# A change to a kernel

A Trainium2 kernel in Tile. Each change is traced through the code before it is run; then its result is given, and at the end why.

## The kernel

This version passes the check below. Parts that the changes do not touch are left out, as marked.

~~~python
from contextlib import ExitStack
import concourse.bass as bass
import concourse.tile as tile
from concourse import mybir
from concourse.masks import make_identity
from concourse._compat import with_exitstack
F32 = mybir.dt.float32
I32 = mybir.dt.int32
BF16 = mybir.dt.bfloat16
AF = mybir.ActivationFunctionType
ALU = mybir.AluOpType
AX = mybir.AxisListType
P = 128
H = 16
DH = 8
HG = 4
NG = H // HG
GB = 4
EPS = 1e-5
NEG = -(2.0 ** 100)
LAG = 4
TILE = 256
LATER = (6, 7, 8, 11, 12, 13, 15)
NORM = 2
SPLIT_2 = 14
AHEAD = 3
WARM = (28, 8, 2)
SPLIT = 11
# ... lines 29 to 44 left out
):
    nc = tc.nc
    B, S, D = x.shape
    S2 = ctxT.shape[2]
    E, _, F = w1.shape
    NFC = F // P
    DX = D + 2
    NGRP = B // GB
    T = GB * S
    const = ctx.enter_context(tc.tile_pool(name="const", bufs=1))
    xs = [const.tile([P, GB, D], F32, tag=f"xs{g}", name=f"xs{g}") for g in range(NGRP)]
    def load_x(g, b=0, n=GB):
        nc.sync.dma_start(
            xs[g][:, b : b + n, :],
            x[g * GB + b : g * GB + b + n].rearrange("b t d -> t b d"),
        )
    def load(src, shape, name, tile=None):
        t = const.tile(shape, F32, tag=name, name=name) if tile is None else tile
        nc.scalar.dma_start(t, src)
        return t
    ones_f = const.tile([P, P], F32, tag="ones_f", name="ones_f")
    tri = const.tile([P, P], F32, tag="tri", name="tri")
    def by_dim(w):
        t = const.tile([P, D], F32, tag="by_dim", name="by_dim", bufs=4)
        nc.vector.tensor_copy(
            t.rearrange("p (c d r) -> p c r d", r=HG, d=DH),
            w.rearrange("p (c r d) -> p c r d", r=HG, d=DH),
        )
        return t
    load_x(0)
    wq_s, wk_s = load(wqT, [P, D], "wq_s", ones_f), load(wkT, [P, D], "wk_s", tri)
# ... lines 76 to 80 left out
    W = {}
    wpg = const.tile([P, D + E], F32, tag="wpg", name="wpg")
    loading = []
    def later(src, shape, name, tile=None):
        t = W[name] = const.tile(shape, F32, tag=name, name=name) if tile is None else tile
        loading.append(lambda: nc.sync.dma_start(t, src))
    hp = ctx.enter_context(tc.tile_pool(name="hp", bufs=1))
    once = hp.tile([P, T], F32, tag="x3T", name="once").rearrange("p (n d) -> p n d", d=D)
# ... lines 89 to 92 left out
    for w, n in ((bq, "bq_s"), (bk, "bk_s")):
        t = W[n] = const.tile([P, 1], F32, tag=n, name=n)
        for c in range(NG):
            loading.append(lambda t=t, w=w, c=c: nc.sync.dma_start(
                t[32 * c : 32 * c + 32],
                w.rearrange("(c r d o) -> c d r o", r=HG, d=DH, o=1)[c],
            ))
    later(bv.rearrange("(p o) -> p o", o=1), [P, 1], "bv_s")
    later(bo.partition_broadcast(P), [P, D], "bo_s")
    later(sim, None, "sim_s", once[:E, 3, :])
    later(temperature.partition_broadcast(E), [E, 1], "tmp_s")
    loading.append(lambda: nc.sync.dma_start(wpg[:, 0:D], wpT))
    def finish_weights():
        nc.vector.tensor_scalar(W["bq_s"], W["bq_s"], float(DH) ** -0.5, None, ALU.mult)
        W["cq_s"], W["ck_s"] = by_dim(W["cq_s"]), by_dim(W["ck_s"])
        t = work.tile([P, P], F32, tag="bvb", name="bvb", bufs=1)
        nc.vector.tensor_copy(t, W["bv_s"].to_broadcast([P, P]))
        yield
        pb = ps_m.tile([P, D], F32, tag="mm", name="pb")
        nc.tensor.matmul(pb, t, W["co_s"], start=True, stop=True)
        yield
        nc.vector.tensor_tensor(W["bo_s"], pb, W["bo_s"], ALU.add)
    WF = 2 * F
    WB = WF + NFC
    WE = WB + D
    we_s = const.tile([P, E, WE], F32, tag="we_s", name="we_s")
# ... lines 119 to 133 left out
    def load_experts():
        for e in range(E):
            yield from load_expert(e)
            yield
        rows.spare()
    gap = const.tile([P, 1], F32, tag="gap", name="gap")
    half_s = const.tile([P, GB], F32, tag="half_s", name="half_s")
    nc.gpsimd.memset(half_s, -0.5)
    ident = const.tile([P, P], F32, tag="ident", name="ident")
    make_identity(nc, ident)
    ident_b = const.tile([P, P], BF16, tag="ident_b", name="ident_b")
    iom = const.tile([P, E], F32, tag="iom", name="iom")
    low = const.tile([P, E, E], F32, tag="low", name="low")
    tid = const.tile([P, 72], F32, tag="tid", name="tid")
    zero = const.tile([P, TILE // P, DX], F32, tag="zero", name="zero")
    tok = const.tile([P, B], F32, tag="tok", name="tok")
    turns = const.tile([1, 4 * E], F32, tag="turns", name="turns")
    def constants():
        ioi = const.tile([P, E], I32, tag="ioi", name="ioi")
        nc.gpsimd.iota(ioi, pattern=[[1, E]], base=-E, channel_multiplier=0)
        nc.gpsimd.tensor_copy(iom, ioi)
        nc.gpsimd.memset(ones_f, 1.0)
        nc.gpsimd.affine_select(
            out=tri, in_=ones_f, compare_op=ALU.is_ge, fill=0.0, base=-1,
            pattern=[[1, P]], channel_multiplier=-1,
        )
        nc.gpsimd.affine_select(
            out=low, in_=ones_f[:, : E * E].rearrange("p (e f) -> p e f", f=E),
            compare_op=ALU.is_ge, fill=0.0, base=0, pattern=[[1, E], [-1, E]],
            channel_multiplier=0,
        )
        tii = work.tile([P, P], I32, tag="bvb", name="tii", bufs=1)[:, :72]
        nc.gpsimd.iota(tii, pattern=[[1, 72]], base=0, channel_multiplier=0)
        nc.gpsimd.tensor_copy(tid, tii)
        nc.gpsimd.tensor_scalar(rows.base, tid[:, :E], float(rows.step), None, ALU.mult)
        tki = work.tile([P, P], I32, tag="bvb", name="tki", bufs=1)[:, :B]
        nc.gpsimd.iota(tki, pattern=[[2 * S, B]], base=0, channel_multiplier=2)
        nc.gpsimd.tensor_copy(tok, tki)
        nc.vector.memset(turns, float(WE))
        nc.vector.memset(turns[:, E - 1 :: E], -float((E - 1) * WE))
        nc.vector.memset(turns[:, 4 * E - 1 :], 0.0)
        nc.vector.memset(zero, 0.0)
        nc.vector.memset(zero[:, :, D : D + 1], float(4 * B * S))
    stat = const.tile([P, B, 2], F32, tag="stat", name="stat")
    rstd = const.tile([P, B], F32, tag="rstd", name="rstd")
    shift = const.tile([P, B], F32, tag="shift", name="shift")
    work = ctx.enter_context(tc.tile_pool(name="work", bufs=2))
    def stats(i):
        g, b = divmod(i, GB)
        st = work.tile([P, nc.vector.BN_STATS_DIM], F32, tag="st", name="st", bufs=4)
        nc.vector.bn_stats(st, xs[g][:, b, :])
        nc.vector.bn_aggr(stat[:, i, :], st)
    def inverse_root(r, v):
        t = work.tile([P, GB], F32, tag="newton", name="newton")[: v.shape[0], : v.shape[1]]
        nc.gpsimd.tensor_tensor(r, v, half_s[: v.shape[0], : v.shape[1]], ALU.pow)
        nc.gpsimd.tensor_tensor(t, r, r, ALU.mult)
        nc.gpsimd.tensor_tensor(t, t, v, ALU.mult)
        nc.gpsimd.tensor_scalar(t, t, -0.5, 1.5, ALU.mult, ALU.add)
        return nc.gpsimd.tensor_tensor(r, r, t, ALU.mult)
    def root(g):
        at = slice(g * GB, (g + 1) * GB)
        v = work.tile([P, GB], F32, tag="var", name="var")
        nc.gpsimd.tensor_scalar(v, stat[:, at, 1], EPS, None, ALU.add)
        inverse_root(rstd[:, at], v)
        nc.gpsimd.tensor_tensor(shift[:, at], stat[:, at, 0], rstd[:, at], ALU.mult)
        return nc.gpsimd.tensor_scalar(shift[:, at], shift[:, at], -1.0, None, ALU.mult)
    def normalised(v, g, b, tag="xn", bufs=2, width=D):
        if b == 0:
            v["xn"] = work.tile([P, GB, width], F32, tag=tag, name=tag, bufs=bufs)
        i = g * GB + b
        nc.scalar.activation(
            v["xn"][:, b, 0:D], xs[g][:, b, :], AF.Identity,
            bias=shift[:, i : i + 1], scale=rstd[:, i : i + 1],
        )
    def add_row(g, row):
        nc.gpsimd.tensor_tensor(
            xs[g], xs[g], row.unsqueeze(1).to_broadcast([P, GB, D]), ALU.add
        )
    def transposed(psum, src, dst):
        tp = psum.tile([P, GB, P], F32, tag="mm", name="tp")
        for b in range(GB):
            nc.tensor.transpose(tp[:, b, :], src[:, b, 0:D], ident)
        nc.scalar.copy(dst, tp.rearrange("p b t -> p (b t)"))
    ps_m = ctx.enter_context(tc.tile_pool(name="ps_m", bufs=2, space=bass.MemoryType.PSUM))
    big = ctx.enter_context(tc.tile_pool(name="big", bufs=1, space=bass.MemoryType.DRAM))
    slot = const.tile([P, B, 2], I32, tag="slot", name="slot")
    class Rows:
        def __init__(self):
# ... lines 222 to 224 left out
            self.more = 2 * SPLIT_2 * T // TILE + E - 1
            self.tiles = 2 * n // TILE + E - 1
            self.most = n // TILE
            assert n % TILE == 0 and self.tiles <= 72 and 2 * SPLIT * T % TILE == 0
            self.step = n + TILE
            size = E * self.step + (E - 1) * TILE
            self.x = big.tile([size, DX], F32, tag="xr", name="xr")
            self.y = big.tile([2 * n, D], F32, tag="yr", name="yr")
            self.base = const.tile([P, E], F32, tag="base", name="base")
            self.seen, self.counts = None, {}
            self.row, self.wat, self.results, self.loads = {}, {}, [], []
        def spare(self):
            n = TILE // P
            i = nc.sync.dma_start(
                self.x[E * self.step :, :].rearrange("(n p h) d -> p n (h d)", p=P, h=n),
                zero.rearrange("p h d -> p (h d)").unsqueeze(1).to_broadcast([P, E - 1, n * DX]),
            )
            apart(i.ins, "x")
    rows = Rows()
    def gate_weights():
        sq = work.tile([P, P], F32, tag="bvb", name="bvb", bufs=1)[:E, :D]
        sn = work.tile([E, 1], F32, tag="sn", name="sn", bufs=1)
        rn = work.tile([E, 1], F32, tag="rn", name="rn", bufs=1)
# ... lines 248 to 255 left out
        pt = ps_m.tile([P, E], F32, tag="mm", name="pt")
        nc.tensor.transpose(pt, sq, ident[:E, :E])
        snT = work.tile([P, E], F32, tag="snT", name="snT", bufs=1)
        yield
        nc.vector.tensor_copy(snT, pt)
        yield
        pg = ps_m.tile([P, E], F32, tag="mm", name="pg")
# ... lines 263 to 265 left out
    def route(g):
        v = {}
        at = slice(g * GB, (g + 1) * GB)
        full = [P, GB, E]
        def over_e(t):
            return t.unsqueeze(2).to_broadcast(full)
        def tiny(name, shape=(P, GB, E)):
            return hp.tile(list(shape), F32, tag=name, name=name)
        def norm(b):
            normalised(v, g, b, "x3", 3, DX)
        def trans():
            v["xT"] = hp.tile([P, T], F32, tag="x3T", name="x3T")
            transposed(ps_m, v["xn"], v["xT"])
        def project(h):
            if h == 0:
                v["ssq"], v["raw"] = tiny("ssq", (P, GB)), tiny("raw")
            pp = ps_m.tile([P, 2, D + E], F32, tag="mm", name="pp")
# ... lines 283 to 293 left out
            if h == 1:
                nc.gpsimd.tensor_scalar(v["ssq"], v["ssq"], 1e-24, None, ALU.max)
                v["rn"] = tiny("rnorm", (P, GB))
                inverse_root(v["rn"], v["ssq"])
                return "apart"
        ioe = iom.unsqueeze(1).to_broadcast(full)
        def largest(n):
            if n == 0:
                v["gate"] = tiny("gate")
                nc.vector.tensor_tensor(v["gate"], v["raw"], over_e(v["rn"]), ALU.mult)
                left = v["gate"]
            else:
                left = tiny("rest")
                nc.vector.scalar_tensor_tensor(
                    left.rearrange("p b e -> p (b e)"),
                    v["h", 0].rearrange("p b e -> p (b e)"), -3.0e38,
                    v["gate"].rearrange("p b e -> p (b e)"), ALU.mult, ALU.add,
                )
            m = v["v", n] = tiny(f"v{n}", (P, GB))
            nc.vector.tensor_reduce(m, left, AX.X, ALU.max)
            h = v["h", n] = tiny(f"h{n}")
            nc.vector.tensor_tensor(h, left, over_e(m), ALU.is_equal)
            nc.vector.tensor_tensor(h, h, ioe, ALU.mult)
            first = v["first", n] = tiny(f"first{n}", (P, GB))
            nc.vector.tensor_reduce(first, h, AX.X, ALU.min)
            nc.vector.tensor_tensor(h, over_e(first), ioe, ALU.is_equal)
        def count():
# ... lines 321 to 338 left out
            rows.counts[g] = rows.seen
            return "apart"
        def place():
            pr = ps_m.tile([P, GB * E], F32, tag="mm", name="pr")
# ... lines 343 to 356 left out
            for k in range(2):
                at_k = tiny(f"at{k}")
                nc.vector.tensor_tensor(at_k, row, v["h", k], ALU.mult)
                f = tiny(f"f{k}", (P, GB))
                nc.vector.tensor_reduce(f, at_k, AX.X, ALU.add)
                nc.vector.tensor_copy(slot[:, at, k], f)
            nc.vector.tensor_copy(v["xn"][:, :, D], tok[:, at])
            nc.vector.tensor_copy(v["xn"][:, :, D + 1], p0)
            v["tail"] = hp.tile([P, GB, 2], F32, tag="tail1", name="tail1", bufs=2)
            nc.vector.tensor_scalar(v["tail"][:, :, 0], tok[:, at], 1.0, None, ALU.add)
            nc.vector.tensor_tensor(v["tail"][:, :, 1], v["e"], p0, ALU.mult)
            sending.extend(
# ... lines 369 to 371 left out
        def scatter(b, k, behind):
# ... lines 373 to 383 left out
            if g >= SPLIT:
                apart(i.ins, "x late")
        return [lambda b=b: norm(b) for b in range(GB)], [
            trans, lambda: project(0), lambda: project(1), lambda: largest(0),
            lambda: largest(1), count, place,
        ]
    def table(late):
        M = rows.most
        lo, hi = (rows.early, rows.tiles) if late else (0, rows.early)
        rounds = 4 if late else 1
        R = rounds * E
        K = rows.row[late] = hp.tile([1, hi - lo], I32, tag=f"row{late}", name="row", bufs=1)
        W = rows.wat[late] = hp.tile([1, hi - lo], I32, tag=f"wat{late}", name="wat", bufs=1)
        v = {}
        def tiny(name, shape):
            v[name] = hp.tile(list(shape), F32, tag=name, name=name, bufs=1)
            return v[name]
        def counts(name, seen):
            pn = ps_m.tile([P, E], F32, tag="mm", name="pn")
            nc.tensor.matmul(pn, ones_f, seen, start=True, stop=True)
            nc.vector.tensor_copy(tiny(name, (1, E)), pn[:1])
        def tiles(name, n, less):
            t = tiny("few", (1, E))
            nc.vector.tensor_scalar(t, v[n], -float(less), None, ALU.add)
            over = tiny("past", (1, 408))[:, : E * M].rearrange("p (e m) -> p e m", m=M)
            nc.vector.tensor_tensor(
                over, t.unsqueeze(2).to_broadcast([1, E, M]),
                v["need"].unsqueeze(1).to_broadcast([1, E, M]), ALU.is_gt,
            )
            nc.vector.tensor_reduce(tiny(name, (1, E)), over, AX.X, ALU.add)
        def begin():
            counts("some", rows.counts[SPLIT - 1])
            nc.vector.tensor_scalar(
                tiny("need", (1, M)), tid[:1, :M], float(TILE), None, ALU.mult
            )
            if late:
                counts("more", rows.counts[SPLIT_2 - 1])
                counts("every", rows.seen)
        def full():
            tiles("t0", "some", TILE - 1)
        def begun():
            tiles("t1", "some", 0)
        def more():
            tiles("t2", "more", 0)
        def every():
            tiles("t3", "every", 0)
        def tails():
            tail = hp.tile([1, E], I32, tag="tail", name="tail", bufs=1)
# ... lines 432 to 434 left out
            def tail_zeros(e):
                r = nc.sync.value_load(
                    tail[0:1, e : e + 1], min_val=e * rows.step,
                    max_val=e * rows.step + B * S,
                )
                i = nc.sync.dma_start(
                    rows.x[bass.ds(r, TILE), :].rearrange("(p h) d -> p h d", p=P), zero
                )
                apart(i.ins, "x")
# ... lines 444 to 460 left out
        def begins():
            n, end = v["n"], v["end"]
            at = tiny("at", (1, R + 1))
            a = at[:, :R].rearrange("p (r e) -> p r e", e=E)
            nc.vector.tensor_tensor(a, n, end, ALU.subtract)
            for r in range(1, rounds):
                nc.vector.tensor_tensor(a[:, r, :], a[:, r, :], v[f"t{r - 1}"], ALU.add)
            nc.vector.tensor_scalar(at[:, R:], end[:, rounds - 1, E - 1 :], -1.0, None, ALU.mult)
            nc.vector.tensor_scalar(at, at, float(TILE), None, ALU.mult)
            nc.vector.tensor_tensor(
                a, a, rows.base[:1].unsqueeze(1).to_broadcast([1, rounds, E]), ALU.add
            )
            nc.vector.tensor_scalar(at[:, R:], at[:, R:], float(E * rows.step), None, ALU.add)
            nc.vector.tensor_tensor(
                tiny("go", (1, R)), at[:, 1:], at[:, :R], ALU.subtract
            )
        def past(i, k):
            m = k - i
            v["past"] = tiny("past", (1, 408))[:, : m * R].rearrange("p (m r) -> p m r", r=R)
            nc.vector.tensor_tensor(
                v["past"], tid[:1, i:k].unsqueeze(2).to_broadcast([1, m, R]),
                v["end"].rearrange("p r e -> p (r e)").unsqueeze(1).to_broadcast([1, m, R]),
                ALU.is_ge,
            )
# ... lines 485 to 498 left out
        for i in range(lo, hi, 12 if late else hi):
# ... lines 500 to 504 left out
            ]
        return steps
    newest, sending, clearing, gathered, ready = [None], [], [], [], [0]
    spots = []
    def apart(inst, group):
        tc.declare_no_dep(inst, group=group, reason="rows of their own")
        tc.add_to_no_dep_group(group, inst)
    def attention(beside):
        jobs = [(cross, g) for cross in (False, True) for g in range(NGRP)]
        NB = len(jobs) * GB
        def pool(stack, name, bufs, space=None, **more):
            more.update({} if space is None else {"space": space})
            return stack.enter_context(tc.tile_pool(name=name, bufs=bufs, **more))
        PSUM = bass.MemoryType.PSUM
        gone = ExitStack()
        keep = (len(jobs) - 1) % 3
        grp = pool(ctx, "grp", 2)
        unit = pool(ctx, "unit", 8)
        ps_t = pool(ctx, "ps_t", 2, PSUM)
        ps_o = pool(ctx, "ps_o", 1, PSUM)
        kept = pool(ctx, "kept", 1)
        heads = pool(gone, "heads", 1)
        ps_s = pool(gone, "ps_s", 3, PSUM)
        def home(n):
            return kept if n == keep else heads
        vms = [
            home(n).tile([P, GB * NG, HG // 2, 48], F32, tag=f"vm{n}", name=f"vm{n}")
            for n in range(3)
        ]
        last = kept.tile([P, NG], F32, tag="last", name="last")
        nc.gpsimd.memset(last, 1.0)
        for sign in (1, -1):
            nc.gpsimd.affine_select(
                out=last, in_=last, compare_op=ALU.is_ge, fill=0.0, base=-31 * sign,
                pattern=[[-32 * sign, NG]], channel_multiplier=sign,
            )
        one = kept.tile([P, 1], F32, tag="one", name="one")
        qhs, khs = (
            [
                home(n).tile([P, HG, GB, S], F32, tag=f"{name}{n}", name=f"{name}{n}")
                for n in range(3)
            ]
            for name in ("qh", "kh")
        )
        def clean(n):
            nc.scalar.copy(
                khs[n].rearrange("p r b t -> p (r b t)"), one.to_broadcast([P, HG * GB * S])
            )
        def clear(n, engine):
            engine.memset(qhs[n], 0.0)
            engine.memset(vms[n], 0.0)
            engine.memset(vms[n][:, :, :, DH :: 32], 1.0)
        for t in (qhs[keep], khs[keep], vms[keep]):
            t = t.rearrange("p a b c -> p (a b c)")
            spots.extend(
                t[:, i : i + 4 * D].rearrange("p (b k d) -> p b k d", k=2, d=D)
                for i in range(0, t.shape[-1], 4 * D)
            )
        G = [dict() for _ in jobs]
        def loads(n):
            if n >= len(jobs) or not jobs[n][0]:
                return
            g = jobs[n][1]
            c = grp.tile([P, GB, S2], F32, tag="ctx", name="ctx")
            nc.sync.dma_start(c, ctxT[:, g * GB : (g + 1) * GB, :])
            m = grp.tile([P, GB, S2], I32, tag="mask", name="mask", bufs=1)
            nc.sync.dma_start(m, mask[g * GB : (g + 1) * GB].rearrange("b t k -> t b k"))
            G[n]["ctx"], G[n]["mask"] = c, m
        def prologue(n):
            cross, g = jobs[n]
            v = G[n]
            K = S2 if cross else S
            wq_, wk_, wv_ = (
                (W["cq_s"], W["ck_s"], W["cv_s"]) if cross else (W["wq_s"], W["wk_s"], wv_s)
            )
            scale = float(DH) ** -0.5 if cross else float(D) ** -0.5
            def norm(b):
                normalised(v, g, b)
                if b < GB - 1:
                    return
                add_row(g, W["bo_s"] if cross else bff_s)
                if cross:
                    v["plain"] = grp.tile([P, GB, S2], BF16, tag="plain", name="plain", bufs=1)
                    nc.vector.tensor_scalar(
                        v["plain"], v["mask"], 0.0, NEG, ALU.is_equal, ALU.mult
                    )
            def trans():
                loads(n + 1)
                v["xnT"] = grp.tile([P, T], F32, tag="xnT", name="xnT", bufs=1)
                transposed(ps_m, v["xn"], v["xnT"])
            def spread(t, K, heads):
                nc.sync.dma_start(
                    heads[0 : P - 3 : 4].rearrange("p r b t -> p r (b t)")[:, :, 0 : GB * K], t
                )
            def query():
                pq = ps_m.tile([P, T], F32, tag="mm", name="pq")
                nc.tensor.matmul(pq, wq_, v["xnT"], start=True, stop=True)
                qT = grp.tile([P, T], F32, tag="qT", name="qT", bufs=1)
                if cross:
                    nc.scalar.activation(qT, pq, AF.Identity, bias=W["bq_s"], scale=scale)
                else:
                    nc.scalar.activation(qT, pq, AF.Copy, scale=scale)
                v["qh"] = qhs[n % 3]
                spread(qT, S, v["qh"])
            def key():
                src = v["ctx"].rearrange("p b k -> p (b k)") if cross else v["xnT"]
                pk = ps_m.tile([P, GB * K], F32, tag="mm", name="pk")
                nc.tensor.matmul(pk, wk_, src, start=True, stop=True)
                kT = grp.tile([P, T], F32, tag="kT", name="kT", bufs=1)[:, : GB * K]
                if cross:
                    nc.scalar.activation(kT, pk, AF.Identity, bias=W["bk_s"])
                else:
                    nc.scalar.copy(kT, pk)
                spread(kT, K, khs[n % 3])
                v["kh"] = khs[n % 3].rearrange("p r b t -> p r (b t)")[:, :, 0 : GB * K]
                v["kh"] = v["kh"].rearrange("p r (b t) -> p r b t", t=K)
            def value():
                pv = ps_m.tile([P, GB, D], F32, tag="mm", name="pv")
                for b in range(GB):
                    src = v["ctx"][:, b, :] if cross else v["xnT"][:, b * S : (b + 1) * S]
                    nc.tensor.matmul(pv[:K, b, :], src, wv_, start=True, stop=True)
                v["v"] = vms[n % 3]
                got = pv[:K].rearrange("p b (q j d) -> p (b q) j d", j=HG, d=DH)
                for k in range(2):
                    nc.scalar.copy(v["v"][:K, :, :, 32 * k : 32 * k + DH], got[:, :, k::2, :])
            return [lambda b=b: norm(b) for b in range(GB)], [trans, query, key, value]
        KB = -(-S2 // 32)
        turned = grp.tile([32 * KB, GB, S], BF16, tag="turned", name="turned", bufs=1)
        def mask_turn(n):
            pm = ps_m.tile([P, GB, S], F32, tag="mm", name="pmask")
            for b in range(GB):
                nc.tensor.matmul(
                    pm[:S2, b, :], G[n]["plain"][:, b, :], ident_b, start=True, stop=True
                )
            nc.scalar.copy(turned[:S2], pm[:S2])
        def mask_out(n):
            v = G[n]
            for side, t in (("by_q", v["plain"]), ("by_k", turned)):
                blocks, width = t.shape[0] // 32, t.shape[1] * t.shape[2]
                v[side] = big.tile([32, blocks, width], BF16, tag=side, name=side, bufs=2)
                nc.sync.dma_start(
                    v[side].rearrange("i j f -> j i f"), t.rearrange("p b w -> p (b w)")
                )
        def mask_in(n, side):
            v = G[n]
            _, blocks, width = v[side].shape
            t = grp.tile([P, blocks, width], BF16, tag=f"in_{side}", name=f"in_{side}")
            nc.sync.dma_start(
                t.rearrange("p j f -> p (j f)"),
                v[side].rearrange("i j f -> i (j f)").unsqueeze(0)
                .to_broadcast([4, 32, blocks * width]),
            )
            v["in", side] = t.rearrange("p j (b w) -> p j b w", b=GB)
        def score_tiles(a, far, t, near):
            tiles = []
            for x, y in zip(far, near):
                if a is not None:
                    n, b = divmod(a, GB)
                    v = G[n]
                    K = S2 if jobs[n][0] else S
                    ps = ps_s.tile([P, HG, K], F32, tag="s", name="ps")
                    v["ps", b, x] = ps
                    rows = slice(32 * x, 32 * x + 31)
                    tiles.append((v, b, rows, ps, "qh", "kh", jobs[n][0] and "by_k"))
                if t is not None:
                    n, b = divmod(t, GB)
                    v = G[n]
                    K = S2 if jobs[n][0] else S
                    pt = ps_t.tile([P, HG, S], F32, tag="t", name="pt")
                    v["pt", b, y] = pt
                    rows = slice(32 * y, 32 * y + 32)
                    tiles.append((v, b, rows, pt[:K], "kh", "qh", jobs[n][0] and "by_q"))
            for r in range(HG):
                for v, b, rows, pt, still, moving, side in tiles:
                    nc.tensor.matmul(
                        pt[:, r, :], v[still][rows, r, b, :], v[moving][rows, r, b, :],
                        start=not side or r == 0, stop=not side,
                    )
            for j in range(S // 32):
                for v, b, rows, pt, _, _, side in tiles:
                    wide = min(32, pt.shape[-1] - 32 * j)
                    if not side or wide <= 0:
                        continue
                    rows = slice(rows.start, rows.start + 32)
                    mine = ident_b[rows, rows.start : rows.start + wide]
                    nc.tensor.matmul(
                        pt[:, :, 32 * j : 32 * j + wide], v["in", side][rows, j, b, :],
                        mine.unsqueeze(1).to_broadcast([32, HG, wide]),
                        start=False, stop=32 * (j + 1) >= pt.shape[-1],
                    )
        def maxima(i, c):
            n, b = divmod(i, GB)
            v = G[n]
            if b % 2 == 0 and c == 0:
                v["m", b // 2] = unit.tile([P, 2, NG, HG], F32, tag="m", name="m", bufs=3)
            nc.vector.tensor_reduce(
                v["m", b // 2][:, b % 2, c, :], v.pop(("ps", b, c)), AX.X, ALU.max,
                negate=True,
            )
        def turn(n, p):
            v = G[n]
            m = v.pop(("m", p)).rearrange("p b c r -> p (b c r)")
            R = NG * HG * 2
            pm = ps_m.tile([P, P], F32, tag="mm", name="pm")
            nc.tensor.transpose(pm[:R], m, ident)
            mt = unit.tile([P, P], F32, tag="mt", name="mt", bufs=2)
            nc.scalar.copy(mt[:R], pm[:R])
            for b in range(2):
                nc.sync.dma_start(
                    v["qh"][31::32, :, 2 * p + b, :], mt[b * NG * HG : (b + 1) * NG * HG]
                )
        def exps(i, c):
            n, b = divmod(i, GB)
            v = G[n]
            K = S2 if jobs[n][0] else S
            pt = v.pop(("pt", b, c))
            e = unit.tile([P, HG, P], F32, tag="e", name="e", bufs=6)
            i = nc.scalar.activation(e[:K], pt[:K], AF.Exp)
            newest[0] = i.ins
            v["e", b, c] = e
        def values(i):
            n, b = divmod(i, GB)
            v = G[n]
            K = S2 if jobs[n][0] else S
            if b % 2 == 0:
                v["o"] = ps_o.tile([P, 2, S // 32, 2, 32], F32, tag="o", name="po")
            for j in range(HG):
                first = j % 2 == 0
                for c in range(NG):
                    w = v["v"][:K, b * NG + c].rearrange("p j w -> p (j w)")
                    at = 48 * (j // 2) + 16 * (j % 2)
                    nc.tensor.matmul(
                        v["o"][32 * c : 32 * c + 32, b % 2, :, j // 2, :],
                        w[:, at : at + 32],
                        v["e", b, c][:K, j, :].rearrange("p (n q) -> p n q", q=32),
                        start=first, stop=not first,
                    )
            if b % 2:
                n8 = 2 * S // 32
                t1 = grp.tile([P, n8, HG, 16], F32, tag="t1", name="t1", bufs=1)
                nc.vector.transpose(
                    t1.rearrange("p n j w -> p (n j w)"),
                    v["o"].rearrange("p b n r w -> p (b n r w)"),
                )
                t2 = grp.tile([P, n8, HG, DH], F32, tag="t2", name="t2", bufs=1)
                def divide():
                    r = grp.tile([P, n8, HG], F32, tag="r", name="r")
                    nc.vector.reciprocal(r, t1[:, :, :, DH])
                    nc.vector.tensor_tensor(
                        t2, t1[:, :, :, 0:DH],
                        r.unsqueeze(3).to_broadcast([P, n8, HG, DH]), ALU.mult,
                    )
                def back():
                    v["aT", b // 2] = grp.tile([P, 2, S], F32, tag="aT", name="aT")
                    nc.vector.transpose(
                        v["aT", b // 2].rearrange("p b q -> p (b q)"),
                        t2.rearrange("p n j d -> p (n j d)"),
                    )
                soon.extend((divide, back))
        def project(n, p):
            cross, g = jobs[n]
            v = G[n]
            wo_ = W["co_s"] if cross else wff_s
            py = ps_m.tile([P, 2, D], F32, tag="mm", name="py")
            for k in range(2):
                nc.tensor.matmul(
                    py[:, k, :], v["aT", p][:, k, :], wo_, start=True, stop=True
                )
            at = slice(2 * p, 2 * p + 2)
            nc.vector.tensor_tensor(xs[g][:, at, :], py, xs[g][:, at, :], ALU.add)
            stats(g * GB + 2 * p)
            def other():
                stats(g * GB + 2 * p + 1)
                if p == 0:
                    return
                root(g)
                v.clear()
                if cross:
                    norms, steps = route(g)
                    bits.extend((now[0] + NORM + w, f) for w, f in enumerate(norms))
                    late.extend((now[0] + w, f) for w, f in zip(LATER, steps))
                    if g in (SPLIT - 1, NGRP - 1):
                        late.append((
                            now[0] + LATER[-1] + 1,
                            lambda: pieces.extend(table(g == NGRP - 1)),
                        ))
            soon.append(other)
        late, soon, now, bits, pieces, idle = [], [], [0], [], [], []
        def prepare(n):
            norms, steps = prologue(n)
            bits.extend((now[0] + 2 * w, f) for w, f in enumerate(norms))
            return steps
        def mask_step(s, half):
            n, k = divmod(s, GB)
            for ahead, what in {
                (3, 0): ((2, mask_turn),),
                (3, 1): ((2, mask_out),),
                (1, 1): ((1, lambda n: mask_in(n, "by_k")),),
                (0, 1): ((0, lambda n: mask_in(n, "by_q")),),
            }.get((k, half), ()):
                if n + ahead < len(jobs) and jobs[n + ahead][0]:
                    what(n + ahead)
        def spin(n):
            warm = ps_m.tile([P, GB, P], F32, tag="mm", name="warm")
            for k in range(0, n, GB):
                m = min(GB, n - k)
                nc.tensor.matmul(
                    warm[:, :m, :], ident, ident.unsqueeze(1).to_broadcast([P, m, P]),
                    start=True, stop=True,
                )
        nc.vector.tensor_reduce(one, last, AX.X, ALU.add)
        spin(WARM[0])
        clean(0)
        clean(1)
        clear(0, nc.gpsimd)
        for g in range(3):
            for i in range(GB):
                stats(g * GB + i)
            root(g)
            if g == 0:
                W["wq_s"], W["wk_s"] = by_dim(wq_s), by_dim(wk_s)
        nc.vector.tensor_copy(ident_b, ident)
        clear(1, nc.vector)
        norms, steps = prologue(0)
        for f in norms + steps:
            f()
        norms, early = prologue(1)
        for f in norms:
            f()
        spin(WARM[1])
        nc.gpsimd.memset(turned, 0.0)
        clear(2, nc.gpsimd)
        clean(2)
        constants()
        background = load_experts()
        steps, todo, weights = [], [], []
        for s in range(NB + LAG + 3):
            if s == NB + 1:
                gone.close()
            a, t, z = s, s - LAG, s - LAG - 1
            n, b = divmod(s + 12, GB)
            if s % GB == 0:
                if 0 < s // GB < NGRP - 4:
                    loading[:0] = [
                        lambda g=s // GB + 4, b=b: load_x(g, b, 2) for b in (0, 2)
                    ]
                if s // GB + 2 < len(jobs):
                    steps = prepare(s // GB + 2)
            if s == 13 * GB:
                weights.extend((finish_weights(), gate_weights()))
            if s % GB == 3:
                todo += steps
                steps = []
            do_a, do_t = a < NB, t in range(NB)
            for half in range(2):
                far = (0, 1) if half == 0 else (2, 3)
                near = (2, 3) if half == 0 else (0, 1)
                score_tiles(a if do_a else None, far, t if do_t else None, near)
                for x, y in zip(far, near):
                    if do_a:
                        maxima(a, x)
                    if do_t:
                        exps(t, y)
                now[0] += 1
                if soon:
                    soon.pop(0)()
                if weights and next(weights[0], weights) is weights:
                    weights.pop(0)
                if half == s % 2 and n < NGRP:
                    stats(s + 12)
                    if b == GB - 1:
                        root(n)
                if half == 0:
                    if bits and bits[0][0] <= now[0]:
                        bits.pop(0)[1]()
                    if z in range(NB):
                        values(z)
                    if a % 2 == 0 and a in range(2, NB + 1):
                        turn((a - 1) // GB, (a - 1) % GB // 2)
                    mask_step(s, half)
                else:
                    for _ in range(2 if s % 2 or len(todo) > 3 - s % GB else 1):
                        if todo:
                            todo.pop(0)()
                    if bits and bits[0][0] <= now[0]:
                        bits.pop(0)[1]()
                    mask_step(s, half)
                if early:
                    early.pop(0)()
                elif s < LAG:
                    spin(WARM[2])
                if late and late[0][0] <= now[0]:
                    late.pop(0)[1]()
                elif pieces:
                    pieces.pop(0)()
                if pieces and half == 0:
                    pieces.pop(0)()
                if sending:
                    sending.pop(0)([newest[0]])
                if clearing:
                    clearing.pop(0)()
                if (s % GB, half) in ((2, 1), (3, 0), (3, 1)):
                    if loading:
                        loading.pop(0)()
                    else:
                        next(background, None)
                if a > NB:
                    beside(2 * (a - NB - 1) + half)
            if z in range(NB) and z % 2:
                todo.insert(0, lambda n=z // GB, p=z % GB // 2: project(n, p))
        def rest():
            if idle:
                idle.pop()
                return True
            for queue in (soon, todo, bits, late, pieces):
                if queue:
                    f = queue.pop(0)
                    if (f[1] if queue is bits or queue is late else f)() == "apart":
                        idle.extend((None, None, None))
                    return True
            return False
        return rest
    def experts(ff, ps_h, ps_y):
        flat = we_s.rearrange("p e w -> p (e w)")
        N = rows.tiles
        V = [dict() for _ in range(N)]
        def fetch(t):
            v = V[t]
            late = t >= rows.early
            n = t - rows.early if late else t
            v["x"] = ff.tile([P, 2, DX], F32, tag="x", name="xr", bufs=4)
            v["w"] = ff.tile([P, WE], F32, tag="w", name="wr", bufs=4)
            row = nc.sync.value_load(
                rows.row[late][0:1, n : n + 1], min_val=0,
                max_val=E * rows.step + (E - 2) * TILE,
            )
            i = nc.sync.dma_start(
                v["x"], rows.x[bass.ds(row, TILE), :].rearrange("(p h) d -> p h d", p=P)
            )
            if not late:
                apart(i.ins, "x late")
            w = nc.vector.value_load(
                rows.wat[late][0:1, n : n + 1], min_val=0, max_val=(E - 1) * WE
            )
            nc.vector.tensor_copy(v["w"], flat[:, bass.ds(w, WE)])
        def turn(t):
            v = V[t]
            tp = ps_m.tile([P, TILE], F32, tag="mm", name="tp")
            for h in range(2):
                nc.tensor.transpose(tp[:, h * P : (h + 1) * P], v["x"][:, h, 0:D], ident)
            v["xT"] = ff.tile([P, TILE], F32, tag="xT", name="xT")
            nc.vector.tensor_copy(v["xT"], tp)
            v["at"] = ff.tile([P, 2], I32, tag="at", name="at", bufs=10)
            nc.vector.tensor_copy(v["at"], v["x"][:, :, D])
        def hidden(t):
            v = V[t]
            v["h"] = ff.tile([P, NFC, TILE], F32, tag="hT", name="hT")
            for c in range(NFC):
                if c % 2 == 0:
                    ph = ps_h.tile([P, 2, TILE], F32, tag="h", name="ph")
# ... lines 965 to 976 left out
        def output(t):
            v = V[t]
            py = ps_y.tile([P, 2, D], F32, tag="y", name="py")
# ... lines 980 to 986 left out
            y = ff.tile([P, 2, D], F32, tag="y", name="yr", bufs=8)
# ... lines 988 to 993 left out
            for h in range(2):
                nc.gpsimd.memset(gap, 0.0)
                i = nc.gpsimd.indirect_dma_start(
                    out=rows.y,
                    out_offset=bass.IndirectOffsetOnAxis(ap=v["at"][:, h : h + 1], axis=0),
                    in_=y[:, h, :], in_offset=None,
                    bounds_check=2 * B * S - 1, oob_is_err=False,
                )
                apart(i.ins, "y")
                rows.results.append((t, i.ins))
                for past, group in rows.loads:
                    if t >= past:
# ... lines 1006 to 1023 left out
    def gather(g, b):
        r = spots.pop(0)
        spots.append(r)
        at = (g * GB + b) * 2 * S
        i = nc.sync.dma_start(
            r, rows.y[at : at + 4 * S, :].rearrange("(b t k) d -> t b k d", k=2, t=S)
        )
        if g < SPLIT_2:
            past, group = rows.half if g < SPLIT else rows.more, f"y{g} {b}"
            rows.loads.append((past, group))
            for t, o in rows.results:
                if t >= past:
                    tc.add_to_no_dep_group(group, o)
            apart(i.ins, group)
        gathered.append((g, b, r))
    def combine():
        g, b, r = gathered.pop(0)
        for k in range(2):
            nc.vector.tensor_tensor(
                xs[g][:, b : b + 2, :], xs[g][:, b : b + 2, :], r[:, :, k, :], ALU.add
            )
        if g >= SPLIT_2:
            nc.scalar.dma_start(
                out[g * GB + b : g * GB + b + 2].rearrange("b t d -> t b d"), xs[g][:, b : b + 2, :]
            )
        elif b == GB - 2:
            nc.sync.dma_start(out[g * GB : (g + 1) * GB].rearrange("b t d -> t b d"), xs[g])
    def after(inst, others):
        for o in others:
            tc.add_manual_dep(
                inst, o.name,
                mybir.DependencyInfo(mybir.DependencyClass.Sync, mybir.DependencyReason.DATA),
                reason="rows in DRAM",
            )
# ... lines 1058 to 1062 left out
    ):
        pools, first = [], []
        def beside(n):
            if n == 0:
                pools.append(ctx.enter_context(
                    tc.tile_pool(name="ff", bufs=3, reuse_waits="tile")
                ))
                for name, bufs in (("ps_h", 2), ("ps_y", 1)):
                    pools.append(ctx.enter_context(tc.tile_pool(
                        name=name, bufs=bufs, space=bass.MemoryType.PSUM, reuse_waits="tile"
                    )))
                first.append(experts(*pools))
            if n < 4 or n > 4:
                next(first[0])
        rest = attention(beside)
        done = [(g, b) for g in range(SPLIT_2) for b in range(0, GB, 2)]
        total, steps = len(done), rows.tiles - rows.half
        for _ in first[0]:
            t = ready[0]
# ... lines 1082 to 1088 left out
            if t == rows.early - AHEAD - 1:
                assert not rest() and not sending and not clearing
            if len(gathered) > 3 or not done:
                for _ in gathered[3:] if done else gathered[:2]:
# ... lines 1093 to 1111 left out
):
# ... lines 1113 to 1146 left out
    for name, a in ins.items():
        a = _np.ascontiguousarray(a)
        arrays[f"in_{name}_dram"] = a
        args[name] = nc.dram_tensor(
            f"in_{name}_dram", a.shape, _mybir.dt.from_np(a.dtype), kind="ExternalInput"
        ).ap()
    args["out"] = nc.dram_tensor(
# ... lines 1154 to 1157 left out
    r = _run(nc, [arrays], core_ids=[0])
    return r.results[0]["out_0_dram"]
~~~

## The check

Each version is built for the chip and then run in the instruction-level simulator with its race detector on. The run must end, and the outputs must be finite and agree with the reference within bounds. A version can fail by a data race, a semaphore race, a deadlock, NaN or inf, wrong values, a read of memory that it has not written, or a refusal by the build. The simulator fills memory that was never written with NaN and refuses most reads of bytes that still belong to an earlier tile. Tile gives a tile its slot at its first write; tiles of one tag take their slots in the order in which the code first writes them, while other ready work may be reordered; a deadlock over slots is found when the kernel is built.

## Change 1, to the kernel above

~~~diff
--- before.py
+++ after.py
@@ -616,19 +616,25 @@
                 else:
                     nc.scalar.copy(kT, pk)
                 spread(kT, K, khs[n % 3])
-                v["kh"] = khs[n % 3].rearrange("p r b t -> p r (b t)")[:, :, 0 : GB * K]
-                v["kh"] = v["kh"].rearrange("p r (b t) -> p r b t", t=K)
+                v["kh"] = khs[n % 3].rearrange("p r b t -> p r (b t)")
             def value():
                 pv = ps_m.tile([P, GB, D], F32, tag="mm", name="pv")
                 for b in range(GB):
                     src = v["ctx"][:, b, :] if cross else v["xnT"][:, b * S : (b + 1) * S]
                     nc.tensor.matmul(pv[:K, b, :], src, wv_, start=True, stop=True)
                 v["v"] = vms[n % 3]
+                if cross and g < 3:
+                    nc.gpsimd.memset(v["v"][64:], 0.0)
+                    nc.gpsimd.memset(v["v"][:K, :, :, DH::32], 1.0)
                 got = pv[:K].rearrange("p b (q j d) -> p (b q) j d", j=HG, d=DH)
                 for k in range(2):
                     nc.scalar.copy(v["v"][:K, :, :, 32 * k : 32 * k + DH], got[:, :, k::2, :])
             return [lambda b=b: norm(b) for b in range(GB)], [trans, query, key, value]
         KB = -(-S2 // 32)
+        masks = {
+            (side, k): grp.tile([P, n], BF16, tag=f"{side}{k}", name=f"{side}{k}", bufs=1)
+            for side, n in (("by_k", KB * T), ("by_q", S // 32 * GB * S2 + S - S2)) for k in range(2)
+        }
         turned = grp.tile([32 * KB, GB, S], BF16, tag="turned", name="turned", bufs=1)
         def mask_turn(n):
             pm = ps_m.tile([P, GB, S], F32, tag="mm", name="pmask")
@@ -648,13 +654,16 @@
         def mask_in(n, side):
             v = G[n]
             _, blocks, width = v[side].shape
-            t = grp.tile([P, blocks, width], BF16, tag=f"in_{side}", name=f"in_{side}")
+            t = masks[side, n % 2]
             nc.sync.dma_start(
-                t.rearrange("p j f -> p (j f)"),
+                t[:, : blocks * width],
                 v[side].rearrange("i j f -> i (j f)").unsqueeze(0)
                 .to_broadcast([4, 32, blocks * width]),
             )
-            v["in", side] = t.rearrange("p j (b w) -> p j b w", b=GB)
+            def block(rows, j, b):
+                at = j * width + b * (width // GB)
+                return t[rows, at : at + S]
+            v["in", side] = block
         def score_tiles(a, far, t, near):
             tiles = []
             for x, y in zip(far, near):
@@ -673,11 +682,15 @@
                     pt = ps_t.tile([P, HG, S], F32, tag="t", name="pt")
                     v["pt", b, y] = pt
                     rows = slice(32 * y, 32 * y + 32)
-                    tiles.append((v, b, rows, pt[:K], "kh", "qh", jobs[n][0] and "by_q"))
+                    tiles.append((v, b, rows, pt, "kh", "qh", jobs[n][0] and "by_q"))
             for r in range(HG):
                 for v, b, rows, pt, still, moving, side in tiles:
+                    K = S2 if side else S
+                    keys = v["kh"][rows, r, b * K : b * K + (K if still == "qh" else S)]
+                    q = v["qh"][rows, r, b, :]
+                    left, right = (q, keys) if still == "qh" else (keys, q)
                     nc.tensor.matmul(
-                        pt[:, r, :], v[still][rows, r, b, :], v[moving][rows, r, b, :],
+                        pt[:, r, :], left, right,
                         start=not side or r == 0, stop=not side,
                     )
             for j in range(S // 32):
@@ -688,7 +701,7 @@
                     rows = slice(rows.start, rows.start + 32)
                     mine = ident_b[rows, rows.start : rows.start + wide]
                     nc.tensor.matmul(
-                        pt[:, :, 32 * j : 32 * j + wide], v["in", side][rows, j, b, :],
+                        pt[:, :, 32 * j : 32 * j + wide], v["in", side](rows, j, b),
                         mine.unsqueeze(1).to_broadcast([32, HG, wide]),
                         start=False, stop=32 * (j + 1) >= pt.shape[-1],
                     )
@@ -731,12 +744,12 @@
             for j in range(HG):
                 first = j % 2 == 0
                 for c in range(NG):
-                    w = v["v"][:K, b * NG + c].rearrange("p j w -> p (j w)")
+                    w = v["v"][:, b * NG + c].rearrange("p j w -> p (j w)")
                     at = 48 * (j // 2) + 16 * (j % 2)
                     nc.tensor.matmul(
                         v["o"][32 * c : 32 * c + 32, b % 2, :, j // 2, :],
                         w[:, at : at + 32],
-                        v["e", b, c][:K, j, :].rearrange("p (n q) -> p n q", q=32),
+                        v["e", b, c][:, j, :].rearrange("p (n q) -> p n q", q=32),
                         start=first, stop=not first,
                     )
             if b % 2:
@@ -833,6 +846,8 @@
             f()
         spin(WARM[1])
         nc.gpsimd.memset(turned, 0.0)
+        for k in range(2):
+            nc.gpsimd.memset(masks["by_q", k], 0.0)
         clear(2, nc.gpsimd)
         clean(2)
         constants()
~~~

### Trace

1. The hunks in order:
   - `key()`: `v["kh"]` becomes the flat view `[P, HG, GB*S]` of `khs[n % 3]`, no longer cut to `GB * K` columns.
   - `value()`: for cross jobs with `g < 3`, two GpSimd memsets of `vms[n % 3]`: partitions 64 up to 0.0, then columns `DH::32` of rows `:K` to 1.0.
   - Two persistent mask tiles per side, tags `by_k0/1` and `by_q0/1` in `grp`.
   - `mask_in`: writes `masks[side, n % 2]` and stores a function `block` under `v["in", side]`.
   - `score_tiles`: the transposed tile is entered as `pt`, not `pt[:K]`; operands come from the flat `kh`, `S` columns wide when `kh` is stationary.
   - Mask matmul: the stationary operand is `block(rows, j, b)`.
   - `values`: `w` and `e` are taken over all partitions instead of `[:K]`.
   - Startup: GpSimd memset of both `by_q` tiles.

2. Shapes. `xs` is `[P, GB, D]` with t on partitions and a 128-wide identity transposes `src[:, b, 0:D]` into `T = GB*S` columns, so S = 128 and T = 512. S2 is not printed as a number. `KB = -(-S2 // 32)`, the clearing of `turned` beyond `turned[:S2]`, the padding `S - S2` and `pt[:K]` all point to S2 < 128, and the memset from row 64 points to S2 >= 64. S2 = 96 serves as an example, and the argument holds for any S2 below 128.

3. Does the wider key operand leave its tile? `keys = v["kh"][rows, r, b * K : b * K + (K if still == "qh" else S)]`. With S2 = 96: b = 0 reads columns 0 to 127, b = 1 reads 96 to 223, b = 3 reads 288 to 415. The row has 512. Columns past `GB*K` = 384 were written by `clean(n)` over the whole tile, and then by self jobs' `spread` of 512 columns. They are written and belong to the same persistent tile. Cross jobs of one residue follow self jobs of that residue, so the contents are finite keys. The surplus columns only feed output rows K and up of `pt`.

4. Do self jobs keep their operands? There `side` is False, so K = S and `b * 128 : b * 128 + 128` is the old slice. For the far side of cross jobs, keys are K wide and `ps` is `[P, HG, K]`; left is q, right is keys, as before. Unchanged.

5. Mask tile bounds. `by_k`: blocks = KB, width = 512, `at = j*512 + b*128`, and the read is 128 long; with KB = 3 the last end is 2*512 + 384 + 128 = 1536 = KB*T. `by_q`: blocks = 4, width = 4*96 = 384; the last start is 3*384 + 3*96 = 1440, end 1568, and the allocation is 4*4*96 + 32 = 1568. The last 32 columns are not covered by the DMA, whose width is 1536, but the startup memset writes them and later DMAs leave them at zero. Every element is written before the first read.

6. Could a mask tile be overwritten while still in use? `mask_in(n, "by_q")` runs at k = 0, half 1 of job n; its tile was last used by job n - 2. The transposed stream lags by `LAG = 4` steps, so the reads of job n - 2 end at s = 4n - 1. `by_k` is written for n + 1 at k = 1 of job n, and job n - 1, which shares that parity, finished its far reads in the previous group of steps. The code order is write after last read, and Tile draws the waits from accesses to the one persistent tile. No stale mask is met.

7. Are the matmuls legal? Stationary keys have 31 or 32 partitions starting at 32y and 128 columns, with a moving q of 128 columns. The output is `pt[:, r, :]`, 128 partitions, in a 4*128*4 = 2048-byte tile, one bank. The mask matmul has `block` 128 columns wide stationary and output `pt[:, :, 32*j : 32*j + 32]`, 128 partitions. The start flag is only at `r == 0` for cross jobs. As the Trainium skill's PSUM page describes, that clears the bits of the whole bank on the written quadrants; now all four quadrants are written by every matmul of the group, so the rule applies evenly.

8. The V side. `memset(v["v"][64:], 0.0)`, then ones on `[:K, :, :, DH::32]`, then ScalarE copies into `[:K, ...]` columns 0 to 7 and 32 to 39. Rows 96 to 127 end as zeros. Cross jobs with g = 0, 1, 2 have consecutive n, so all three `vms` residues get this once; later cross jobs write only `[:K]` and keep those zeros. All 128 rows of `w` are written, and the surplus rows are zero.

9. The other operand in `values`: `v["e", b, c][:, j, :].rearrange(...)`, all 128 partitions. Who writes rows K to 127 of `e`? The only producer is `exps`, which the diff does not touch:
   `e = unit.tile([P, HG, P], F32, tag="e", name="e", bufs=6)` followed by `nc.scalar.activation(e[:K], pt[:K], AF.Exp)`, with `K = S2 if jobs[n][0] else S`.
   - First trip, s = 4, job 0 (self): K = 128, the whole tile is written and the read is covered.
   - Last self job: the same.
   - First cross job, n = NGRP: with K = 96, rows 0 to 95 are written. Rows 96 to 127 of this tile get no write from anything.

   The printed hunk offsets agree that `exps` is unchanged: the mask matmul hunk and the `values` hunk both shift by +13, so no line is inserted between them.

10. Do the zero rows of V rescue it? Arithmetically, 0 times a finite leftover is 0, and the slots of tag `e` held finite exponentials of self jobs. Yet the matmul reads the bytes themselves. `e` is a fresh tile in one of six rotating slots, not a persistent one; its rows 96 to 127 still hold data of the tile six allocations earlier, and the check refuses such a read whatever it is multiplied by. `pt` rows 96 to 127 now hold scores in PSUM, but nothing carries them into `e`.

11. Could something earlier fail? The self jobs run unchanged, reading full 128-row operands, which are written. The added GpSimd memsets touch only SBUF, and their starts at partitions 0 and 64 are plain. The space change is two tiles of S - S2 bf16 columns, 128 bytes per partition for the example. The kernel's left-out lines are not needed for steps 9 and 10.

12. Weighing: masks, keys and V padding are written before they are read. The `e` operand is not: from the first cross job's `values`, every matmul reads rows S2 to 127 of a tile whose only writer stops at row S2. This is met on any schedule, provided S2 < S, as the padding code implies. The forecast is a refused read of memory that still belongs to an earlier tile, before any output comparison.

Verdict before the run: it reads memory that it has not written, or goes out of bounds (chance of passing: 4 in 100).

### Result

The version read memory that it had not written, or went out of bounds.

~~~text
RuntimeError: Attempt to read data for sbuf tensor e_6833 (id: 808) accessed memory that's potentially conflicting with
  - e_6699 (line 734, id: 794)
~~~

## Trying a fix

Steps 9 and 10 found this fault: `e_6833` is a cross job's tile, read by `values` past row `K`, and `e_6699` an earlier tile of its slot. `exps` must write every row; change 1 already fills all of `pt`, so the exponential can cover it.

~~~diff
--- before.py
+++ after.py
@@ -730,8 +730,7 @@
             n, b = divmod(i, GB)
             v = G[n]
-            K = S2 if jobs[n][0] else S
             pt = v.pop(("pt", b, c))
             e = unit.tile([P, HG, P], F32, tag="e", name="e", bufs=6)
-            i = nc.scalar.activation(e[:K], pt[:K], AF.Exp)
+            i = nc.scalar.activation(e, pt, AF.Exp)
             newest[0] = i.ins
             v["e", b, c] = e
~~~

Each `e` is now written whole from a `pt` whose 128 rows the widened matmuls fill, and zero rows of `v["v"]` cancel the surplus. The new risk is an infinite surplus exponential, since zero times infinity is NaN: the subtracted maximum covers only real keys, so a fully masked query could do it. The two overlapping Pool memsets in `value` start at different partitions and might race once the first fault is gone. No space is added; a pass is likely. Chance of passing: 77 in 100.

The patched version passed the check.

The pass confirms that full tiles of `e` are readable once `exps` writes them from the full `pt`; the patched version was not run on a chip. The patch cures the fault and keeps the widened operands. It gives up indifference to surplus scores: their exponentials must be finite. A memset of `e[64:]` to 0.0 before the old activation was another place, not tried. No race of the `value` memsets was reported.

## Why change 1 failed

For most reads, a tile that rotates through slots must be written on each use wherever it is read, since untouched rows can still belong to an older tile. The rule comes from the check. Before the change, the `[:K]` slices on both operands of `values` kept the reads inside what `exps` wrote.

On a chip the arithmetic of the failing version likely survives (not run). The leftover rows hold exponentials that self jobs wrote over all 128 partitions, finite because row 31 of `qh` carries the negated maximum. They meet V rows that the failing version's memsets made zero, so each product is 0. Only the checker objects.

The trace in hindsight. The forecast was right. Step 9 decided it, and step 10 said rightly why zero V rows do not satisfy the check. The patched version passed with those V rows and masks as change 1 left them.

Step 7 is false in a detail: "Stationary keys have 31 or 32 partitions". Keys are stationary only in the near tiles, whose rows are `slice(32 * y, 32 * y + 32)`, always 32; the 31-row slice goes with `q` stationary.

Step 2 rested on an unprinted S2; the result confirms that some rows stay uncovered, not the value 96. Step 10's "six allocations earlier" is a guess: the message shows an earlier `e`, not the count.

To carry over. When a change widens a matmul operand from `[:K]` to all partitions, find the writer of the added rows for each of the two operands. Zeroing one operand's padding does not make the other's unwritten rows readable.
